# A change to a kernel

A Trainium2 kernel in raw Bass. Each change is traced through the code before it is run; then its result is given, and at the end why.

## The inputs

The reference program's inputs, by name, type and shape:

~~~text
x: float32 [3125, 64]
src: int32 [100000]
dst: int32 [100000]
edge_attr_32: float32 [100000, 32]
edge_attr_64: float32 [100000, 64]
edge_attr_9: float32 [100000, 9]
edge_weight: float32 [100000]
L0_gnn_Wq: float32 [64, 128]
L0_gnn_Cqk: float32 [64, 9, 128]
L0_gnn_Cv: float32 [64, 9, 128]
L0_gnn_k_w1: float32 [64, 64]
L0_gnn_k_b1: float32 [64]
L0_gnn_k_w2: float32 [64, 128]
L0_gnn_k_b2: float32 [128]
L0_gnn_v_w1: float32 [64, 64]
L0_gnn_v_b1: float32 [64]
L0_gnn_v_w2: float32 [64, 128]
L0_gnn_v_b2: float32 [128]
L0_gnn_W_out: float32 [128, 64]
L0_gnn_W_self: float32 [64, 64]
L0_gnn_gamma: float32 [64]
L0_gnn_beta: float32 [64]
L1_gnn_W_w: float32 [64, 64]
L1_gnn_W_b: float32 [64]
L1_gnn_attn_w: float32 [128, 4]
L1_gnn_attn_b: float32 [4]
L1_gnn_decay_rate: float32 [1]
L1_gnn_proj_w: float32 [256, 64]
L1_gnn_proj_b: float32 [64]
L1_gnn_ln_g: float32 [64]
L1_gnn_ln_b: float32 [64]
L2_gnn_W1: float32 [3, 64, 64]
L2_gnn_W2: float32 [3, 64, 64]
L2_gnn_gamma: float32 [3, 64]
L2_gnn_beta: float32 [3, 64]
L2_gnn_eps: float32 [3]
L3_gnn_W_msg1: float32 [160, 128]
L3_gnn_b_msg1: float32 [128]
L3_gnn_g_msg: float32 [128]
L3_gnn_be_msg: float32 [128]
L3_gnn_W_msg2: float32 [128, 128]
L3_gnn_b_msg2: float32 [128]
L3_gnn_W_upd1: float32 [192, 128]
L3_gnn_b_upd1: float32 [128]
L3_gnn_g_upd: float32 [128]
L3_gnn_be_upd: float32 [128]
L3_gnn_W_upd2: float32 [128, 64]
L3_gnn_b_upd2: float32 [64]
~~~

## The kernel

This version passes the check below. Parts that the changes do not touch are left out, as marked.

~~~python
from contextlib import ExitStack
import numpy as np
import concourse.bass as bass
from concourse import mybir
F32 = mybir.dt.float32
I32 = mybir.dt.int32
ALU = mybir.AluOpType
ACT = mybir.ActivationFunctionType
AX_X = mybir.AxisListType.X
P = 128
N, D, E = 3125, 64, 100000
NB = 25
NP = P * NB
PV = N // NB
SC = 512
CH = SC // P
T = 2 * -(-E // (2 * SC))
# ... lines 18 to 22 left out
HEADS1 = 4
# ... lines 24 to 26 left out
W1 = HEADS1 * D + HEADS1
# ... lines 28 to 34 left out
    def at(self, n):
        return n + self.base
    def passed(self, n):
        self.base += n
def known_ge(t, k):
    return t >= k if isinstance(t, int) else True
def known_lt(t, k):
    return t < k if isinstance(t, int) else True
def run_steps(eng, body, steps, before=0, after=0, first=4):
# ... lines 44 to 50 left out
def build(nc, a, out):
    with ExitStack() as top:
# ... lines 53 to 66 left out
        bank = [top.enter_context(nc.psum_tensor(f"bank{i}", [P, 512], F32)) for i in range(8)]
        names = {}
        def S(name):
            if name not in names:
                names[name] = Sem(nc, top, name)
            return names[name]
        ident = sb(top, "ident", [P, P])
# ... lines 74 to 125 left out
        def turn(jobs):
# ... lines 127 to 132 left out
            with nc.Block() as block:
                @block.tensor
                def _(pe):
                    for k, (src, dst, w, back, g, n) in enumerate(work):
                        if k >= 2:
                            pe.wait_ge(emptied.h, emptied.at(k - 1))
                        for j in range(n):
                            if back:
                                mm = nc.tensor.transpose(bank[k % 2][:, j * w:(j + 1) * w],
                                                         src[:, (g + j) * P:(g + j + 1) * P], ident[0:w, 0:w])
                            else:
                                mm = nc.tensor.transpose(bank[k % 2][0:w, j * P:(j + 1) * P],
# ... lines 145 to 157 left out
        def product_T(terms, m, dst, func=ACT.Copy):
            made, emptied = S("turned"), S("emptied")
            cuts = [(c, min(512, NP - c)) for c in range(0, NP, 512)]
            with nc.Block() as block:
                @block.tensor
                def _(pe):
                    for k, (c, n) in enumerate(cuts):
                        if k >= 2:
                            pe.wait_ge(emptied.h, emptied.at(k - 1))
                        for j, (lhsT, rhs) in enumerate(terms):
                            mm = nc.tensor.matmul(bank[k % 2][0:m, 0:n], lhsT, rhs[:, c:c + n],
# ... lines 169 to 177 left out
        def product_rows(terms, w, dst, bias=None):
# ... lines 179 to 181 left out
            with nc.Block() as block:
                @block.tensor
                def _(pe):
                    for k, (g, n) in enumerate(cuts):
                        if k >= 2:
                            pe.wait_ge(emptied.h, emptied.at(k - 1))
                        for b in range(n):
                            for j, (tform, weights) in enumerate(terms):
                                mm = nc.tensor.matmul(bank[k % 2][:, b * w:(b + 1) * w],
# ... lines 191 to 264 left out
        def prepare():
            ZW = EP * D // P // 16
            with ExitStack() as ctx:
# ... lines 268 to 278 left out
                before = sb(ctx, "before", [P, 2, NB])
# ... lines 280 to 293 left out
                with nc.Block() as block:
# ... lines 295 to 365 left out
                    def _(sp):
# ... lines 367 to 375 left out
                        sp.dma_start(rows1[EP:EP + 1, :], zero[0:1, 0:W1]).then_inc(sent.h, 16)
# ... lines 377 to 388 left out
        def gather_step(pool, t, par, i, what, steps, idx_in, slots_free, gathered):
            if not (known_ge(t, 0) and known_lt(t, steps)):
# ... lines 391 to 395 left out
            nc.gpsimd.sem_inc(S("pool_turn").h, 1)
            for dst, table, index in what(par):
                nc.gpsimd.indirect_dma_start(out=dst, out_offset=None, in_=table,
                                             in_offset=bass.IndirectOffsetOnAxis(ap=index, axis=0)
                                             ).then_inc(gathered[par].h, 16)
        def edges(d, t):
            return d[bass.ds(t * SC, SC)]
        def layer0_edges():
            with ExitStack() as ctx:
# ... lines 405 to 412 left out
                gx = sb(ctx, "gx", [P, 2, CH, 2 * D])
# ... lines 414 to 426 left out
                pd = sb(ctx, "pd", [P, 2, 2 * SC])
                pv = sb(ctx, "pv", [P, SC])
                num = sb(ctx, "num", [P, 2, SC])
                den = sb(ctx, "den", [P, 2, SC])
# ... lines 431 to 441 left out
                idx_in, ef_in, sh_in, rst_in = ([S(f"{n}{j}") for j in range(2)] for n in ("idx_in", "feat_in", "sh_in", "rst_in"))
                gathered, stored = ([S(f"{n}{j}") for j in range(2)] for n in ("gathered", "stored"))
                xT, qT, h_ps, hid_ok, wk_ps, wk_ok, wv_ps, wv_ok = (S(n) for n in (
                    "xT", "qT", "h_ps", "hid_ok", "wk_ps", "wk_ok", "wv_ps", "wv_ok"))
                z_ok, k_ps, v_ps, kw_ok, qk_ok, s_ps, mx_ok, arg_ok = (S(n) for n in (
                    "z_ok", "k_ps", "v_ps", "kw_ok", "qk_ok", "s_ps", "mx_ok", "arg_ok"))
                pd_ok, val_ok, pv_ok, scanned, o_ps, o_ok, tmp_ok, sub_ok = (S(n) for n in (
                    "pd_ok", "val_ok", "pv_ok", "scanned", "o_ps", "o_ok", "tmp_ok", "sub_ok"))
                def gathers(par):
                    for j in range(CH):
                        yield gx[:, par, j, :], tab_dup, idx[:, par, j:j + 1]
                    for j in range(CH):
                        yield gq[:, par, j, :], tab_q, idx[:, par, CH + j:CH + j + 1]
                with nc.Block() as block:
                    @block.sync
                    def _(sp):
                        def body(t, par, i):
                            if known_lt(t, T):
                                if known_ge(t, 2):
                                    sp.wait_ge(gathered[par].h, gathered[par].at(i * (16 * 2 * CH)))
# ... lines 462 to 469 left out
                                if known_ge(t, 2):
                                    sp.wait_ge(arg_ok.h, arg_ok.at(t - 1))
                                sp.dma_start(rst[:, par, :], edges(reset_add, t).partition_broadcast(P)).then_inc(rst_in[par].h, 16)
                            if known_ge(t, 3):
                                u = t - 3
                                sp.wait_ge(o_ok.h, o_ok.at(u + 1))
# ... lines 476 to 481 left out
                    def _(pool):
                        run_steps(pool, lambda t, par, i: gather_step(pool, t, par, i, gathers, T, idx_in, (xT, qT), gathered), T)
                    @block.tensor
                    def _(pe):
                        def heads_in(t, par, i):
# ... lines 487 to 490 left out
                            pe.wait_ge(gathered[par].h, gathered[par].at((i + 1) * (16 * 2 * CH)))
                            if known_ge(t, 1):
                                pe.wait_ge(z_ok.h, z_ok.at(t))
                            for c in range(CH):
                                mm = nc.tensor.transpose(bX[:, c * P:(c + 1) * P], gx[:, par, c, :], ident[:])
                            mm.then_inc(xT.h, 1)
                        def queries_in(t, par, i):
                            if known_ge(t, 1):
                                pe.wait_ge(qk_ok.h, qk_ok.at(t))
                            for c in range(CH):
                                mm = nc.tensor.transpose(bQ[:, c * P:(c + 1) * P], gq[:, par, c, :], ident[:])
                            mm.then_inc(qT.h, 1)
                        def contract(bankx, coef, par, pairs_of):
                            for j in pairs_of:
                                n = P if j < ZPAIRS - 1 else D
                                mm = nc.tensor.matmul(bankx[:], coef[0:n, j, :], z[0:n, par, j, :],
                                                      start=(j == 0), stop=(j == ZPAIRS - 1))
                            return mm
                        def body(t, par, i):
                            nxt = (t + 1, 1 - par, i + par)
                            mid = known_ge(t, 0) and known_lt(t, T)
                            if mid:
                                pe.wait_ge(hid_ok.h, hid_ok.at(t + 1))
                                if isinstance(t, int) and t == 1:
                                    pe.wait_ge(wv_ok.h, wv_ok.at(1))
                                if known_ge(t, 2):
                                    pe.wait_ge(o_ok.h, o_ok.at(t - 1))
                                nc.tensor.matmul(bW[:], w2[0:D, :], hid[0:D, par, :], start=True, stop=True).then_inc(wk_ps.h, 1)
                            if known_lt(t, T - 1):
                                heads_in(*nxt)
                            if mid:
                                pe.wait_ge(wk_ok.h, wk_ok.at(t + 1))
                                nc.tensor.matmul(bW[:], w2[D:P, :], hid[D:P, par, :], start=True, stop=True).then_inc(wv_ps.h, 1)
# ... lines 524 to 526 left out
                                contract(bK, ck, par, range(ZPAIRS)).then_inc(k_ps.h, 1)
                            if known_ge(t, 1):
                                pe.wait_ge(scanned.h, scanned.at(2 * t))
                                if known_ge(t, 2):
                                    pe.wait_ge(o_ok.h, o_ok.at(t - 1))
                                if mid:
                                    pe.wait_ge(wv_ok.h, wv_ok.at(t + 1))
                                for c in range(CH):
                                    nc.tensor.transpose(bO[:, c * P:(c + 1) * P], num[:, 1 - par, c * P:(c + 1) * P], ident[:])
                                for c in range(CH):
                                    mm = nc.tensor.transpose(bW[:, c * P:(c + 1) * P], den[:, 1 - par, c * P:(c + 1) * P], ident[:])
                                mm.then_inc(o_ps.h, 1)
                            if mid:
# ... lines 540 to 542 left out
                                pe.wait_ge(qk_ok.h, qk_ok.at(t + 1))
                                if known_ge(t, 1):
                                    pe.wait_ge(arg_ok.h, arg_ok.at(t))
                                nc.tensor.matmul(bS[:], headsum[:], qk[:], start=True, stop=True).then_inc(s_ps.h, 1)
                                contract(bV, cv, par, range(2, ZPAIRS)).then_inc(v_ps.h, 1)
                            if known_lt(t, T - 1):
# ... lines 549 to 551 left out
                    def _(act):
                        def body(t, par, i):
                            mid = known_ge(t, 0) and known_lt(t, T)
                            if mid:
                                act.wait_ge(wk_ps.h, wk_ps.at(t + 1))
# ... lines 557 to 559 left out
                            if known_lt(t, T - 1):
                                act.wait_ge(h_ps.h, h_ps.at(t + 2))
                                if known_ge(t, 1):
                                    act.wait_ge(wv_ps.h, wv_ps.at(t))
                                nc.scalar.activation(hid[:, 1 - par, :], bH[:], ACT.Relu, bias=b1[:]).then_inc(hid_ok.h, 1)
                            if mid:
                                act.wait_ge(wv_ps.h, wv_ps.at(t + 1))
# ... lines 567 to 569 left out
                            if known_ge(t, 1):
                                act.wait_ge(o_ps.h, o_ps.at(t))
                                if known_ge(t, 3):
                                    act.wait_ge(stored[1 - par].h, stored[1 - par].at((i - 1 + par) * 16))
                                nc.scalar.activation(o[:, 1 - par, :, 0:P], bO[:].rearrange("p (c w) -> p c w", w=P), ACT.Copy)
                                nc.scalar.activation(o[:, 1 - par, :, P:W0], bW[:].rearrange("p (c h r) -> p c h r", c=CH, h=HEADS0)[:, :, :, 0],
                                                     ACT.Copy).then_inc(o_ok.h, 1)
                            if mid:
                                act.wait_ge(arg_ok.h, arg_ok.at(t + 1))
                                if known_ge(t, 2):
                                    act.wait_ge(scanned.h, scanned.at(2 * (t - 1)))
                                nc.scalar.activation(pd[:, par, :], arg[:, par, :], ACT.Exp).then_inc(pd_ok.h, 1)
                        run_steps(act, body, T, before=1, after=1)
                    @block.vector
                    def _(dve):
                        nc.vector.memset(mx[:, 1, :], -BIG).then_inc(tmp_ok.h, 1)
                        nc.vector.memset(num[:, 1, :], 0.0).then_inc(tmp_ok.h, 1)
                        nc.vector.memset(den[:, 1, :], 0.0).then_inc(tmp_ok.h, 1)
                        dve.wait_ge(tmp_ok.h, tmp_ok.at(3))
                        tmp_ok.passed(3)
                        def body(t, par, i):
                            old = 1 - par
                            mid = known_ge(t, 0) and known_lt(t, T)
                            if known_lt(t, T - 1):
                                dve.wait_ge(xT.h, xT.at(t + 2))
                                dve.wait_ge(sh_in[old].h, sh_in[old].at((i + par + 1) * 32))
                                if known_ge(t, 1):
                                    dve.wait_ge(v_ps.h, v_ps.at(t))
# ... lines 598 to 601 left out
                            if known_ge(t, 1):
                                dve.wait_ge(pd_ok.h, pd_ok.at(t))
                                dve.wait_ge(val_ok.h, val_ok.at(t))
                                nc.vector.tensor_tensor(pv[:], pd[:, old, 0:SC], val[:, old, :], ALU.mult).then_inc(pv_ok.h, 1)
                                if known_ge(t, 3):
                                    dve.wait_ge(o_ps.h, o_ps.at(t - 2))
                                nc.vector.tensor_tensor_scan(den[:, old, :], pd[:, old, SC:2 * SC], pd[:, old, 0:SC],
                                                             den[:, par, SC - 1:SC], ALU.mult, ALU.add).then_inc(scanned.h, 1)
                                dve.wait_ge(pv_ok.h, pv_ok.at(t))
                                nc.vector.tensor_tensor_scan(num[:, old, :], pd[:, old, SC:2 * SC], pv[:],
                                                             num[:, par, SC - 1:SC], ALU.mult, ALU.add).then_inc(scanned.h, 1)
                            if mid:
                                dve.wait_ge(k_ps.h, k_ps.at(t + 1))
# ... lines 615 to 620 left out
                                nc.vector.tensor_tensor(qk[:], kw[:], bQ[:], ALU.mult).then_inc(qk_ok.h, 1)
# ... lines 622 to 624 left out
                                nc.vector.tensor_tensor_scan(mx[:, par, 1:SC + 1], rst[:, par, :], bS[:],
                                                             mx[:, old, SC:SC + 1], ALU.add, ALU.max).then_inc(mx_ok.h, 1)
                                dve.wait_ge(mx_ok.h, mx_ok.at(t + 1))
                                nc.vector.tensor_tensor(arg[:, par, SC:2 * SC], mx[:, par, 0:SC], rst[:, par, :], ALU.add).then_inc(sub_ok.h, 1)
                                nc.vector.tensor_tensor(arg[:, par, 0:SC], bS[:], mx[:, par, 1:SC + 1], ALU.subtract)
                                dve.wait_ge(sub_ok.h, sub_ok.at(t + 1))
                                nc.vector.tensor_tensor(arg[:, par, SC:2 * SC], arg[:, par, SC:2 * SC], mx[:, par, 1:SC + 1],
                                                        ALU.subtract).then_inc(arg_ok.h, 1)
                                dve.wait_ge(v_ps.h, v_ps.at(t + 1))
                                dve.wait_ge(wv_ok.h, wv_ok.at(t + 1))
                                nc.vector.tensor_tensor(val[:, par, :], wv[:], bV[:], ALU.mult).then_inc(val_ok.h, 1)
                        run_steps(dve, body, T, before=1, after=1)
                for j in range(2):
                    for s, n in ((idx_in, 16), (ef_in, 16), (sh_in, 32), (rst_in, 16), (gathered, 32 * CH), (stored, 16)):
                        s[j].passed(n * T2)
                for s in (xT, qT, h_ps, hid_ok, wk_ps, wk_ok, wv_ps, wv_ok, z_ok, k_ps, v_ps, kw_ok, qk_ok, s_ps,
                          mx_ok, arg_ok, pd_ok, val_ok, pv_ok, o_ps, o_ok, sub_ok):
                    s.passed(T)
                scanned.passed(2 * T)
        def layer1_edges():
            with ExitStack() as ctx:
                aw = sb(ctx, "aw", [P, HEADS1])
                lw = sb(ctx, "lw", [P, P])
                ab = sb(ctx, "ab", [P, 1])
                pick = sb(ctx, "pick1", [P, HEADS1])
                spread = sb(ctx, "spread1", [P, 2, P])
                idx = sb(ctx, "idx1", [P, 2, 2 * CH], I32)
                gx = sb(ctx, "gx1", [P, 2, CH, 2 * D])
                pair = sb(ctx, "pair1", [P, 2, SC])
                xs = sb(ctx, "xs1", [P, 2, SC])
                rst = sb(ctx, "rst1", [P, 2, SC])
                dec = sb(ctx, "dec1", [P, 2, SC])
                lr = sb(ctx, "lr1", [P, SC])
                sc = sb(ctx, "sc1", [P, SC])
                mx = sb(ctx, "mx1", [P, 2, SC + 1])
                run = sb(ctx, "run1", [P, SC])
                gap = sb(ctx, "gap1", [P, 2, SC])
                arg = sb(ctx, "arg1", [P, 2 * SC])
                pd = sb(ctx, "pd1", [P, 2, 2 * SC])
                pv = sb(ctx, "pv1", [P, 2, SC])
                num = sb(ctx, "num1", [P, 2, 2, SC])
                den = sb(ctx, "den1", [P, 2, SC])
                o = sb(ctx, "o1", [P, 2, CH, W1])
                load_all([(aw[0:D, :], a["attn_w"][D:2 * D, :]), (aw[D:P, :], a["attn_w"][0:D, :]), (pick[:], a["pick1"]),
                          (spread[:], a["spread1"].rearrange("r (g m) -> r g m", g=2))]
                         + [(ab[32 * h:32 * (h + 1), :], a["attn_b"][h:h + 1].partition_broadcast(32)) for h in range(HEADS1)])
                bA, bL, bP0, bD0, bP1, bD1, bO0, bO1 = bank
                idx_in, rst_in, dec_in, gathered, stored = ([S(f"{n}{j}") for j in range(2)] for n in (
# ... lines 673 to 680 stand in the diff
                    for j in range(CH):
                        yield gx[:, par, j, 0:D], tab_row, idx[:, par, CH + j:CH + j + 1]
                with nc.Block() as block:
                    @block.sync
                    def _(sp):
                        def body(t, par, i):
                            if known_lt(t, T):
                                if known_ge(t, 2):
                                    sp.wait_ge(gathered[par].h, gathered[par].at(i * (32 * CH)))
                                sp.dma_start(idx[:, par, :], a["idx"][bass.ds(t, 1)].rearrange("t p j -> p (t j)")).then_inc(idx_in[par].h, 16)
                                if known_ge(t, 2):
                                    sp.wait_ge(lr_ok.h, lr_ok.at(t - 1))
                                sp.dma_start(dec[:, par, :], edges(decay_row, t).partition_broadcast(P)).then_inc(dec_in[par].h, 16)
                                if known_ge(t, 2):
                                    sp.wait_ge(sub_ok.h, sub_ok.at(t - 1))
                                sp.dma_start(rst[:, par, :], edges(reset_add, t).partition_broadcast(P)).then_inc(rst_in[par].h, 16)
                            if known_ge(t, 4):
                                u = t - 4
                                sp.wait_ge(o_ok.h, o_ok.at(u + 1))
                                sp.dma_start(rows1[bass.ds(u * SC, SC), :].rearrange("(c p) w -> p c w", p=P),
                                             o[:, par, :, :]).then_inc(stored[par].h, 16)
                        run_steps(sp, body, T, after=4)
                        for j in range(2):
                            sp.wait_ge(stored[j].h, stored[j].at(16 * T2))
                    @block.gpsimd
                    def _(pool):
                        run_steps(pool, lambda t, par, i: gather_step(pool, t, par, i, gathers, T, idx_in, (aT,), gathered), T)
# ... lines 708 to 757 stand in the diff
                                if known_ge(t, 2):
                                    act.wait_ge(pv_ok.h, pv_ok.at(t - 1))
                                nc.scalar.activation(xs[0:D, par, :], pair[D:P, par, :], ACT.Copy)
                                nc.scalar.activation(xs[D:P, par, :], pair[D:P, par, :], ACT.Copy).then_inc(xs_ok.h, 1)
                            if known_lt(t, T - 1):
                                act.wait_ge(aT.h, aT.at(t + 2))
# ... lines 764 to 778 stand in the diff
                                    act.wait_ge(pd_ok.h, pd_ok.at(t))
                                nc.scalar.activation(arg[:, 0:SC], gap[:, par, :], ACT.Relu, scale=-1.0).then_inc(arg_ok.h, 1)
# ... lines 781 to 789 stand in the diff
                        for h in range(HEADS1):
                            ins = nc.vector.tensor_copy(lw[:, 32 * h:32 * (h + 1)], aw[:, h:h + 1].to_broadcast([P, 32]))
                        ins.then_inc(tmp_ok.h, 1)
                        nc.vector.memset(mx[:, 1], -BIG).then_inc(tmp_ok.h, 1)
                        nc.vector.memset(num[:, 1], 0.0).then_inc(tmp_ok.h, 1)
                        nc.vector.memset(den[:, 1], 0.0).then_inc(tmp_ok.h, 1)
# ... lines 796 to 807 stand in the diff
                                nc.vector.scalar_tensor_tensor(out=lr[:], in0=bL[:], scalar=ab[:], in1=dec[:, par, :],
                                                               op0=ALU.add, op1=ALU.mult).then_inc(lr_ok.h, 1)
                                nc.vector.tensor_copy(mx[:, par, 0:1], mx[:, old, SC:SC + 1])
                                dve.wait_ge(lr_ok.h, lr_ok.at(t + 1))
                                nc.vector.scalar_tensor_tensor(out=sc[:], in0=lr[:], scalar=0.2, in1=lr[:],
                                                               op0=ALU.mult, op1=ALU.max).then_inc(sc_ok.h, 1)
                                dve.wait_ge(rst_in[par].h, rst_in[par].at((i + 1) * 16))
                                dve.wait_ge(sc_ok.h, sc_ok.at(t + 1))
                                nc.vector.tensor_tensor_scan(mx[:, par, 1:SC + 1], rst[:, par, :], sc[:],
                                                             mx[:, old, SC:SC + 1], ALU.add, ALU.max).then_inc(mx_ok.h, 1)
# ... lines 818 to 831 stand in the diff
                        run_steps(dve, body, T, after=1)
                tmp_ok.passed(4)
# ... lines 834 to 840 stand in the diff
        def layer2_edges(layer):
            with ExitStack() as ctx:
                idx = sb(ctx, f"idx2_{layer}", [P, 2, 2 * CH], I32)
                gx = sb(ctx, f"gx2_{layer}", [P, 2, CH, 2 * D])
                keep = sb(ctx, f"keep2_{layer}", [P, 2, SC])
                sums = sb(ctx, f"sums2_{layer}", [P, 2, SC])
                o = sb(ctx, f"o2_{layer}", [P, 2, CH, 2 * D])
                idx_in, keep_in, gathered, stored = ([S(f"{n}{j}") for j in range(2)] for n in (
                    "idx_in", "rst_in", "gathered", "stored"))
                xT, scanned, o_ps, o_ok, tmp_ok = (S(n) for n in ("xT", "scanned", "o_ps", "o_ok", "tmp_ok"))
                def gathers(par):
                    for j in range(CH):
                        for half in range(2):
                            yield gx[:, par, j, half * D:(half + 1) * D], tab_row, idx[:, par, half * CH + j:half * CH + j + 1]
                with nc.Block() as block:
                    @block.sync
                    def _(sp):
                        def body(t, par, i):
                            if known_lt(t, T2):
                                if known_ge(t, 2):
                                    sp.wait_ge(gathered[par].h, gathered[par].at(i * (32 * CH)))
                                sp.dma_start(idx[:, par, :], a["idx_halves"][bass.ds(t, 1)].rearrange("t p j -> p (t j)")).then_inc(idx_in[par].h, 16)
                                if known_ge(t, 2):
                                    sp.wait_ge(scanned.h, scanned.at(t - 1))
                                sp.dma_start(keep[0:D, par, :], edges(keep_mul, t).partition_broadcast(D)).then_inc(keep_in[par].h, 16)
                                sp.dma_start(keep[D:P, par, :], edges(keep_mul, t + T2).partition_broadcast(D)).then_inc(keep_in[par].h, 16)
                            if known_ge(t, 3):
                                u = t - 3
                                sp.wait_ge(o_ok.h, o_ok.at(u + 1))
                                sp.dma_start(rows2[bass.ds(u * SC, SC), :].rearrange("(c p) w -> p c w", p=P),
                                             o[:, 1 - par, :, :]).then_inc(stored[1 - par].h, 16)
                        run_steps(sp, body, T2, after=3)
                        for j in range(2):
                            sp.wait_ge(stored[j].h, stored[j].at(8 * T2))
                    @block.gpsimd
                    def _(pool):
                        run_steps(pool, lambda t, par, i: gather_step(pool, t, par, i, gathers, T2, idx_in, (xT,), gathered), T2)
                    @block.tensor
                    def _(pe):
                        def body(t, par, i):
                            if known_lt(t, T2):
                                pe.wait_ge(gathered[par].h, gathered[par].at((i + 1) * (32 * CH)))
                                if known_ge(t, 2):
                                    pe.wait_ge(scanned.h, scanned.at(t - 1))
                                for c in range(CH):
                                    mm = nc.tensor.transpose(bank[par][:, c * P:(c + 1) * P], gx[:, par, c, :], ident[:])
                                mm.then_inc(xT.h, 1)
                            if known_ge(t, 1):
                                pe.wait_ge(scanned.h, scanned.at(t))
                                if known_ge(t, 3):
                                    pe.wait_ge(o_ok.h, o_ok.at(t - 2))
                                for c in range(CH):
                                    mm = nc.tensor.transpose(bank[3 - par][:, c * P:(c + 1) * P], sums[:, 1 - par, c * P:(c + 1) * P], ident[:])
                                mm.then_inc(o_ps.h, 1)
                        run_steps(pe, body, T2, after=1)
                    @block.vector
                    def _(dve):
                        nc.vector.memset(sums[:, 1, :], 0.0).then_inc(tmp_ok.h, 1)
                        dve.wait_ge(tmp_ok.h, tmp_ok.at(1))
                        def body(t, par, i):
                            dve.wait_ge(xT.h, xT.at(t + 1))
                            dve.wait_ge(keep_in[par].h, keep_in[par].at((i + 1) * 32))
                            if known_ge(t, 2):
                                dve.wait_ge(o_ps.h, o_ps.at(t - 1))
                            if known_ge(t, 1):
                                dve.wait_ge(scanned.h, scanned.at(t))
                            nc.vector.tensor_tensor_scan(sums[:, par, :], keep[:, par, :], bank[par][:],
                                                         sums[:, 1 - par, SC - 1:SC], ALU.mult, ALU.add).then_inc(scanned.h, 1)
                        run_steps(dve, body, T2)
                    @block.scalar
                    def _(act):
                        def body(t, par, i):
                            act.wait_ge(o_ps.h, o_ps.at(t + 1))
                            if known_ge(t, 2):
                                act.wait_ge(stored[par].h, stored[par].at(i * 16))
                            nc.scalar.activation(o[:, par, :, :], bank[2 + par][:].rearrange("p (c w) -> p c w", w=P),
                                                 ACT.Copy).then_inc(o_ok.h, 1)
                        run_steps(act, body, T2)
                tmp_ok.passed(1)
                for j in range(2):
                    for s, n in ((idx_in, 16), (keep_in, 32), (gathered, 32 * CH), (stored, 16)):
                        s[j].passed(n * T2 // 2)
                for s in (xT, scanned, o_ps, o_ok):
                    s.passed(T2)
        def layer3_edges():
            EF = 32
            with ExitStack() as ctx:
# ... lines 928 to 933 left out
                gx = sb(ctx, "gx3", [P, 2, CH, 2 * D])
# ... lines 935 to 937 left out
                pair = sb(ctx, "pair3", [P, 2, SC])
# ... lines 939 to 948 left out
                with nc.Block() as block:
                    @block.vector
                    def _(dve):
# ... lines 952 to 958 left out
                        chain(dve, nc.vector.memset(pair[D:P, 1, :], 0.0))
                bA, bH, bT, bO = (bank[2 * k:2 * k + 2] for k in range(4))
                idx_in, ea_in, hold_in, keep_in, dst_in, gathered, stored = ([S(f"{n}{j}") for j in range(2)] for n in (
                    "idx_in", "feat_in", "hold_in", "rst_in", "sh_in", "gathered", "stored"))
                aT, src_ok, dst_ok, h_ps, sq_ok, ssum_ok, var_ok, rstd_ok, nrm_ok = (S(n) for n in (
                    "xT", "hid_ok", "z_ok", "h_ps", "wk_ok", "v_ps", "wv_ok", "pd_ok", "kw_ok"))
                t_ps, si_ok, scanned, o_ps, o_ok = (S(n) for n in ("k_ps", "pv_ok", "scanned", "o_ps", "o_ok"))
                def gathers(par):
                    for j in range(CH):
                        yield gx[:, par, j, 0:D], tab_row, idx[:, par, j:j + 1]
                with nc.Block() as block:
                    @block.sync
                    def _(sp):
                        def body(t, par, i):
                            old = 1 - par
                            if known_lt(t, T - 1):
                                if known_ge(t, 1):
                                    sp.wait_ge(gathered[old].h, gathered[old].at((i + par) * (16 * CH)))
                                sp.dma_start(idx[:, old, :], a["idx"][bass.ds(t + 1, 1)].rearrange("t p j -> p (t j)")).then_inc(idx_in[old].h, 16)
                                if known_ge(t, 1):
                                    sp.wait_ge(aT.h, aT.at(t))
                                    nc.sync.sem_inc(S("sp_turn").h, 1)
                                sp.dma_start(gx[:, old, :, D:2 * D], dst_first[bass.ds(t * SC + SC, SC), :].rearrange("(c p) w -> p c w", p=P)
                                             ).then_inc(dst_in[old].h, 16)
                                if known_ge(t, 1):
                                    sp.wait_ge(dst_ok.h, dst_ok.at(t))
                                    nc.sync.sem_inc(S("sp_turn").h, 1)
                                sp.dma_start(hold[D:P, old, :], edges(keep_mul, t + 1).partition_broadcast(D)).then_inc(hold_in[old].h, 16)
                            if known_ge(t, 0) and known_lt(t, T):
                                if known_ge(t, 2):
                                    sp.wait_ge(h_ps.h, h_ps.at(t - 1))
                                    nc.sync.sem_inc(S("sp_turn").h, 1)
                                sp.dma_start(ea[0:EF, par, :], a["ea"][:, bass.ds(t * SC, SC)]).then_inc(ea_in[par].h, 16)
                            if known_ge(t, 3):
                                u = t - 3
                                if known_ge(t, 5):
                                    sp.wait_ge(scanned.h, scanned.at(t - 4))
                                sp.dma_start(keep[:, old, :], edges(keep_mul, u).partition_broadcast(P)).then_inc(keep_in[old].h, 16)
                            if known_ge(t, 5):
                                u = t - 5
                                sp.wait_ge(o_ok.h, o_ok.at(u + 1))
# ... lines 1000 to 1002 left out
                        for u in (T - 2, T - 1):
                            sp.wait_ge(o_ok.h, o_ok.at(u + 1))
# ... lines 1005 to 1009 left out
                    def _(pool):
                        def body(t, par, i):
                            old = 1 - par
                            gather_step(pool, t, par, i, gathers, T, idx_in, (aT,), gathered)
# ... lines 1014 to 1020 left out
                    def _(pe):
                        def body(t, par, i):
                            old = 1 - par
                            if known_lt(t, T - 1):
                                pe.wait_ge(gathered[old].h, gathered[old].at((i + par + 1) * (16 * CH)))
# ... lines 1026 to 1029 left out
                                for c in range(CH):
                                    mm = nc.tensor.transpose(bA[old][:, c * P:(c + 1) * P], gx[:, old, c, :], ident[:])
                                mm.then_inc(aT.h, 1)
                            if known_ge(t, 2) and known_lt(t, T + 2):
# ... lines 1034 to 1036 left out
                                for c in range(CH):
                                    mm = nc.tensor.transpose(bT[par][:, c * P:(c + 1) * P], nrm[:, par, c * P:(c + 1) * P], ident[:])
                                mm.then_inc(t_ps.h, 1)
                            if known_ge(t, 0) and known_lt(t, T):
# ... lines 1041 to 1045 left out
                                for c in range(CH):
                                    cut_c = slice(c * P, (c + 1) * P)
                                    nc.tensor.matmul(bH[par][:, cut_c], pair[:, par, cut_c], wab[:], start=True, stop=False)
                                    mm = nc.tensor.matmul(bH[par][:, cut_c], ea[:, par, cut_c], wc[:], start=False, stop=True)
                                mm.then_inc(h_ps.h, 1)
                            if known_ge(t, 3):
                                pe.wait_ge(scanned.h, scanned.at(t - 2))
                                if known_ge(t, 5):
                                    pe.wait_ge(o_ok.h, o_ok.at(t - 4))
                                for c in range(CH):
                                    mm = nc.tensor.transpose(bO[old][:, c * P:(c + 1) * P], sums[:, old, c * P:(c + 1) * P], ident[:])
                                mm.then_inc(o_ps.h, 1)
                        run_steps(pe, body, T, before=1, after=3, first=6)
                    @block.scalar
                    def _(act):
                        def body(t, par, i):
                            old = 1 - par
                            if known_ge(t, 1) and known_lt(t, T + 1):
# ... lines 1064 to 1067 left out
                            if known_ge(t, 4):
                                act.wait_ge(o_ps.h, o_ps.at(t - 3))
                                if known_ge(t, 6):
                                    act.wait_ge(stored[par].h, stored[par].at((i - 2) * 16))
                                nc.scalar.activation(o[:, par, :, :], bO[par][:].rearrange("p (c w) -> p c w", w=P), ACT.Copy).then_inc(o_ok.h, 1)
                            if known_lt(t, T - 1):
                                act.wait_ge(aT.h, aT.at(t + 2))
                                if known_ge(t, 1):
                                    act.wait_ge(h_ps.h, h_ps.at(t))
                                nc.scalar.activation(pair[0:D, old, :], bA[old][0:D, :], ACT.Copy).then_inc(src_ok.h, 1)
                            if known_ge(t, 2) and known_lt(t, T + 2):
                                act.wait_ge(t_ps.h, t_ps.at(t - 1))
                                if known_ge(t, 4):
                                    act.wait_ge(scanned.h, scanned.at(t - 3))
# ... lines 1082 to 1084 left out
                    def _(dve):
                        def body(t, par, i):
                            old = 1 - par
                            if known_ge(t, 2) and known_lt(t, T + 2):
# ... lines 1089 to 1094 left out
                            if known_ge(t, 1) and known_lt(t, T + 1):
# ... lines 1096 to 1101 left out
                            if known_lt(t, T - 1):
                                dve.wait_ge(aT.h, aT.at(t + 2))
# ... lines 1104 to 1108 left out
                                nc.vector.tensor_tensor_scan(pair[D:P, old, :], hold[D:P, old, :], bA[old][D:P, :],
                                                             pair[D:P, par, SC - 1:SC], ALU.mult, ALU.add).then_inc(dst_ok.h, 1)
                            if known_ge(t, 3):
                                dve.wait_ge(si_ok.h, si_ok.at(t - 2))
                                dve.wait_ge(keep_in[old].h, keep_in[old].at((i + par - 1) * 16))
                                if known_ge(t, 5):
                                    dve.wait_ge(o_ps.h, o_ps.at(t - 4))
                                if known_ge(t, 4):
                                    dve.wait_ge(scanned.h, scanned.at(t - 3))
                                nc.vector.tensor_tensor_scan(sums[:, old, :], keep[:, old, :], si[:, old, :],
                                                             sums[:, par, SC - 1:SC], ALU.mult, ALU.add).then_inc(scanned.h, 1)
                        run_steps(dve, body, T, before=1, after=3, first=6)
                for j in range(2):
                    for s, n in ((idx_in, 16), (ea_in, 16), (hold_in, 16), (keep_in, 16), (dst_in, 16), (gathered, 16 * CH), (stored, 16)):
                        s[j].passed(n * T2)
                for s in (aT, src_ok, dst_ok, h_ps, sq_ok, ssum_ok, var_ok, rstd_ok, nrm_ok, t_ps, si_ok, scanned, o_ps, o_ok):
# ... lines 1125 to 1309 left out
    before = np.concatenate([np.full(1, -1, dst.dtype), dst[:-1]])
# ... lines 1311 to 1350 left out
~~~

## The check

Each version is built for the chip and then run in the instruction-level simulator with its race detector on. The run must end, and the outputs must be finite and agree with the reference within bounds. A version can fail by a data race, a semaphore race, a deadlock, NaN or inf, wrong values, a read of memory that it has not written, or a refusal by the build. The simulator fills memory that was never written with NaN and refuses most reads of bytes that still belong to an earlier tile.

## Change 1, to the kernel above

~~~diff
--- before.py
+++ after.py
@@ -673,8 +673,8 @@
                     "idx_in", "rst_in", "feat_in", "gathered", "stored"))
                 aT, pair_ok, xs_ok, l_ps, lr_ok, sc_ok, mx_ok, sub_ok, arg_ok, gap_ok = (S(n) for n in (
                     "xT", "hid_ok", "wk_ok", "s_ps", "wv_ok", "kw_ok", "mx_ok", "sub_ok", "arg_ok", "val_ok"))
-                pd_ok, f_ps, pv_ok, den_ok, scanned, o_ps, o_ok, tmp_ok = (S(n) for n in (
-                    "pd_ok", "k_ps", "pv_ok", "qk_ok", "scanned", "o_ps", "o_ok", "tmp_ok"))
+                pd_ok, p_ps, d_ps, pv_ok, den_ok, scanned, den_ps, dn_ok, o_ps, o_ok, tmp_ok = (S(n) for n in (
+                    "pd_ok", "k_ps", "v_ps", "pv_ok", "qk_ok", "scanned", "wk_ps", "wv_ps", "o_ps", "o_ok", "tmp_ok"))
                 def gathers(par):
                     for j in range(CH):
                         yield gx[:, par, j, D:2 * D], tab_row, idx[:, par, j:j + 1]
@@ -708,50 +708,56 @@
                     @block.tensor
                     def _(pe):
                         pe.wait_ge(tmp_ok.h, tmp_ok.at(1))
-                        def turn_in(t, par, i):
-                            pe.wait_ge(gathered[par].h, gathered[par].at((i + 1) * (32 * CH)))
-                            if known_ge(t, 1):
-                                pe.wait_ge(pair_ok.h, pair_ok.at(t))
-                            for c in range(CH):
-                                mm = nc.tensor.transpose(bA[:, c * P:(c + 1) * P], gx[:, par, c, :], ident[:])
-                            mm.then_inc(aT.h, 1)
                         def body(t, par, i):
                             old = 1 - par
-                            if known_ge(t, 0) and known_lt(t, T):
-                                pe.wait_ge(pair_ok.h, pair_ok.at(t + 1))
-                                if isinstance(t, int) and t in (1, 2):
-                                    pe.wait_ge(lr_ok.h, lr_ok.at(t))
-                                if known_ge(t, 3):
-                                    pe.wait_ge(o_ok.h, o_ok.at(t - 2))
-                                nc.tensor.matmul(bL[:], lw[:], pair[:, par, :], start=True, stop=True).then_inc(l_ps.h, 1)
-                            if known_ge(t, 1) and known_lt(t, T + 1):
-                                pe.wait_ge(pd_ok.h, pd_ok.at(t))
-                                if known_ge(t, 2):
-                                    pe.wait_ge(scanned.h, scanned.at(2 * (t - 1)))
-                                for g, bp, bd in ((0, bP0, bD0), (1, bP1, bD1)):
-                                    nc.tensor.matmul(bp[:], spread[:, g, :], pd[:, old, 0:SC], start=True, stop=True)
-                                    mm = nc.tensor.matmul(bd[:], spread[:, g, :], pd[:, old, SC:2 * SC], start=True, stop=True)
-                                mm.then_inc(f_ps.h, 1)
                             if known_lt(t, T - 1):
-                                turn_in(t + 1, old, i + par)
+                                pe.wait_ge(gathered[old].h, gathered[old].at((i + par + 1) * (32 * CH)))
+                                if known_ge(t, 0):
+                                    pe.wait_ge(pair_ok.h, pair_ok.at(t + 1))
+                                for c in range(CH):
+                                    mm = nc.tensor.transpose(bA[:, c * P:(c + 1) * P], gx[:, old, c, :], ident[:])
+                                mm.then_inc(aT.h, 1)
                             if known_ge(t, 2):
-                                pe.wait_ge(scanned.h, scanned.at(2 * (t - 1)))
                                 pe.wait_ge(den_ok.h, den_ok.at(t - 1))
                                 if known_lt(t, T):
                                     pe.wait_ge(lr_ok.h, lr_ok.at(t + 1))
+                                else:
+                                    pe.wait_ge(dn_ok.h, dn_ok.at(t - 2))
+                                for c in range(CH):
+                                    mm = nc.tensor.matmul(bL[:, c * HEADS1:(c + 1) * HEADS1], den[:, par, c * P:(c + 1) * P], pick[:],
+                                                          start=True, stop=True)
+                                mm.then_inc(den_ps.h, 1)
+                                pe.wait_ge(scanned.h, scanned.at(2 * (t - 1)))
                                 if known_ge(t, 3):
                                     pe.wait_ge(o_ok.h, o_ok.at(t - 2))
-                                for c in range(CH):
-                                    nc.tensor.matmul(bL[:, c * HEADS1:(c + 1) * HEADS1], den[:, par, c * P:(c + 1) * P], pick[:],
-                                                     start=True, stop=True)
                                 for g, b in ((0, bO0), (1, bO1)):
                                     for c in range(CH):
                                         mm = nc.tensor.transpose(b[:, c * P:(c + 1) * P], num[:, par, g, c * P:(c + 1) * P], ident[:])
                                 mm.then_inc(o_ps.h, 1)
+                            if known_lt(t, T - 1):
+                                pe.wait_ge(pair_ok.h, pair_ok.at(t + 2))
+                                if known_ge(t, 0):
+                                    pe.wait_ge(lr_ok.h, lr_ok.at(t + 1))
+                                if known_ge(t, 2):
+                                    pe.wait_ge(dn_ok.h, dn_ok.at(t - 1))
+                                nc.tensor.matmul(bL[:], lw[:], pair[:, old, :], start=True, stop=True).then_inc(l_ps.h, 1)
+                            if known_ge(t, 0) and known_lt(t, T):
+                                pe.wait_ge(pd_ok.h, pd_ok.at(t + 1))
+                                if known_ge(t, 1):
+                                    pe.wait_ge(pv_ok.h, pv_ok.at(t))
+                                for g, bp in ((0, bP0), (1, bP1)):
+                                    mm = nc.tensor.matmul(bp[:], spread[:, g, :], pd[:, par, 0:SC], start=True, stop=True)
+                                mm.then_inc(p_ps.h, 1)
+                                for g, bd in ((0, bD0), (1, bD1)):
+                                    if known_ge(t, 1):
+                                        pe.wait_ge(scanned.h, scanned.at(2 * t - 1 + g))
+                                    mm = nc.tensor.matmul(bd[:], spread[:, g, :], pd[:, par, SC:2 * SC], start=True, stop=True)
+                                mm.then_inc(d_ps.h, 1)
                         run_steps(pe, body, T, before=1, after=2)
                     @block.scalar
                     def _(act):
                         def body(t, par, i):
+                            old = 1 - par
                             mid = known_ge(t, 0) and known_lt(t, T)
                             if mid:
                                 act.wait_ge(pair_ok.h, pair_ok.at(t + 1))
@@ -764,15 +770,13 @@
                                 if known_ge(t, 1):
                                     act.wait_ge(l_ps.h, l_ps.at(t))
                                     act.wait_ge(xs_ok.h, xs_ok.at(t))
-                                nc.scalar.activation(pair[:, 1 - par, :], bA[:], ACT.Copy).then_inc(pair_ok.h, 1)
+                                nc.scalar.activation(pair[:, old, :], bA[:], ACT.Copy).then_inc(pair_ok.h, 1)
                             if known_ge(t, 2):
-                                act.wait_ge(o_ps.h, o_ps.at(t - 1))
+                                act.wait_ge(den_ps.h, den_ps.at(t - 1))
                                 if known_ge(t, 4):
                                     act.wait_ge(stored[par].h, stored[par].at((i - 1) * 16))
-                                nc.scalar.activation(o[:, par, :, 2 * P:W1], bL[:, 0:CH * HEADS1].rearrange("p (c w) -> p c w", w=HEADS1), ACT.Copy)
-                                for g, b in ((0, bO0), (1, bO1)):
-                                    ins = nc.scalar.activation(o[:, par, :, g * P:(g + 1) * P], b[:].rearrange("p (c w) -> p c w", w=P), ACT.Copy)
-                                ins.then_inc(o_ok.h, 1)
+                                nc.scalar.activation(o[:, par, :, 2 * P:W1], bL[:, 0:CH * HEADS1].rearrange("p (c w) -> p c w", w=HEADS1),
+                                                     ACT.Copy).then_inc(dn_ok.h, 1)
                             if mid:
                                 act.wait_ge(gap_ok.h, gap_ok.at(t + 1))
                                 if known_ge(t, 1):
@@ -781,9 +785,14 @@
                                 nc.scalar.activation(arg[:, SC:2 * SC], gap[:, par, :], ACT.Relu).then_inc(arg_ok.h, 1)
                                 act.wait_ge(arg_ok.h, arg_ok.at(2 * t + 2))
                                 if known_ge(t, 2):
-                                    act.wait_ge(f_ps.h, f_ps.at(t - 1))
+                                    act.wait_ge(d_ps.h, d_ps.at(t - 1))
                                     act.wait_ge(den_ok.h, den_ok.at(t - 1))
                                 nc.scalar.activation(pd[:, par, :], arg[:], ACT.Exp, scale=-1.0).then_inc(pd_ok.h, 1)
+                            if known_ge(t, 2):
+                                act.wait_ge(o_ps.h, o_ps.at(t - 1))
+                                for g, b in ((0, bO0), (1, bO1)):
+                                    ins = nc.scalar.activation(o[:, par, :, g * P:(g + 1) * P], b[:].rearrange("p (c w) -> p c w", w=P), ACT.Copy)
+                                ins.then_inc(o_ok.h, 1)
                         run_steps(act, body, T, before=1, after=2)
                     @block.vector
                     def _(dve):
@@ -796,12 +805,6 @@
                         dve.wait_ge(tmp_ok.h, tmp_ok.at(4))
                         def body(t, par, i):
                             old = 1 - par
-                            if known_ge(t, 1):
-                                dve.wait_ge(pd_ok.h, pd_ok.at(t))
-                                if known_ge(t, 3):
-                                    dve.wait_ge(o_ps.h, o_ps.at(t - 2))
-                                nc.vector.tensor_tensor_scan(den[:, old, :], pd[:, old, SC:2 * SC], pd[:, old, 0:SC],
-                                                             den[:, par, SC - 1:SC], ALU.mult, ALU.add).then_inc(den_ok.h, 1)
                             if known_ge(t, 0) and known_lt(t, T):
                                 dve.wait_ge(l_ps.h, l_ps.at(t + 1))
                                 dve.wait_ge(dec_in[par].h, dec_in[par].at((i + 1) * 16))
@@ -818,14 +821,24 @@
                                 dve.wait_ge(mx_ok.h, mx_ok.at(t + 1))
                                 nc.vector.tensor_tensor(run[:], mx[:, par, 0:SC], rst[:, par, :], ALU.add).then_inc(sub_ok.h, 1)
                                 dve.wait_ge(sub_ok.h, sub_ok.at(t + 1))
+                                if known_ge(t, 2):
+                                    dve.wait_ge(arg_ok.h, arg_ok.at(2 * (t - 1)))
                                 nc.vector.tensor_tensor(gap[:, par, :], sc[:], run[:], ALU.subtract).then_inc(gap_ok.h, 1)
                             if known_ge(t, 1):
-                                dve.wait_ge(f_ps.h, f_ps.at(t))
+                                dve.wait_ge(pd_ok.h, pd_ok.at(t))
+                                if known_ge(t, 3):
+                                    dve.wait_ge(o_ps.h, o_ps.at(t - 2))
+                                nc.vector.tensor_tensor_scan(den[:, old, :], pd[:, old, SC:2 * SC], pd[:, old, 0:SC],
+                                                             den[:, par, SC - 1:SC], ALU.mult, ALU.add).then_inc(den_ok.h, 1)
+                                dve.wait_ge(p_ps.h, p_ps.at(t))
                                 dve.wait_ge(xs_ok.h, xs_ok.at(t))
+                                if known_ge(t, 2):
+                                    dve.wait_ge(scanned.h, scanned.at(2 * (t - 1)))
                                 for g, bp in ((0, bP0), (1, bP1)):
                                     ins = nc.vector.tensor_tensor(pv[:, g, :], bp[:], xs[:, old, :], ALU.mult)
                                 ins.then_inc(pv_ok.h, 1)
                                 dve.wait_ge(pv_ok.h, pv_ok.at(t))
+                                dve.wait_ge(d_ps.h, d_ps.at(t))
                                 for g, bd in ((0, bD0), (1, bD1)):
                                     nc.vector.tensor_tensor_scan(num[:, old, g, :], bd[:], pv[:, g, :],
                                                                  num[:, par, g, SC - 1:SC], ALU.mult, ALU.add).then_inc(scanned.h, 1)
@@ -834,7 +847,7 @@
                 for j in range(2):
                     for s, n in ((idx_in, 16), (dec_in, 16), (rst_in, 16), (gathered, 32 * CH), (stored, 16)):
                         s[j].passed(n * T2)
-                for s in (aT, pair_ok, xs_ok, l_ps, lr_ok, sc_ok, mx_ok, sub_ok, gap_ok, pd_ok, f_ps, pv_ok, den_ok, o_ps, o_ok):
+                for s in (aT, pair_ok, xs_ok, l_ps, lr_ok, sc_ok, mx_ok, sub_ok, gap_ok, pd_ok, p_ps, d_ps, pv_ok, den_ok, den_ps, dn_ok, o_ps, o_ok):
                     s.passed(T)
                 scanned.passed(2 * T)
                 arg_ok.passed(2 * T)
~~~

### Trace

1. The diff, hunk by hunk.
- Names: `f_ps` goes. `p_ps` (k_ps), `d_ps` (v_ps), `den_ps` (wk_ps) and `dn_ok` (wv_ps) arrive.
- PE: the body becomes A (transposes into bA, step t+1), B (den into bL, num into bO0/bO1, step t-2), C (logits into bL, step t+1), D (bP, then bD, step t).
- ACT: the den copy signals `dn_ok`; the pd guard uses `d_ps`; the num copies into `o` move after the exp.
- DVE: the den scan moves behind gap; waits on `arg_ok`, `p_ps`, `scanned` and `d_ps` are added.
- Tail: the `passed(T)` list takes the new names.

2. Semaphore names. Do any two layer1 variables share a name? The list reads xT, hid_ok, wk_ok, s_ps, wv_ok, kw_ok, mx_ok, sub_ok, arg_ok, val_ok, pd_ok, k_ps, v_ps, pv_ok, qk_ok, scanned, wk_ps, wv_ps, o_ps, o_ok, tmp_ok: all distinct. Layer0 passes wk_ps, wv_ps and v_ps by T, so their bases are right on entry. Increments in layer1: `p_ps` and `d_ps` for t = 0..T-1, `den_ps` and `dn_ok` for t = 2..T+1, T each. The tail passes T for all four, so layer3's use of v_ps and k_ps starts at the right base.

3. First trips on PE. At t=-1, par=1, old=0, i=-1: A waits `gathered[0]` at (i+par+1)=1 full step, transposes and gives aT=1. ACT at t=-1 copies to pair[0], pair_ok=1. C waits `pair_ok.at(1)` and gives l_ps=1. At t=0, A waits pair_ok 1 before bA is rewritten; C waits pair_ok 2 and lr_ok 1; D waits pd_ok 1. DVE reaches lr_ok 1 from l_ps 1 and goes on to gap_ok 1. ACT at t=0 needs aT 2 (given by A) and gap_ok 1, then gives pd_ok 1. Nothing circular.

4. bL, shared by logits and den sums. Middle trip t=10: C at t=9 wrote step 10, l_ps=11. B at t=10 waits `lr_ok.at(11)`, DVE's read of step 10, then writes den for step 8, den_ps=9. C waits `dn_ok.at(9)`, ACT's read of that, then writes step 11. DVE reads bL only after l_ps=12. At t=T-1, B waits lr_ok T. At t=T, `dn_ok.at(T-2)` covers step T-3's sums, written at T-1; at t=T+1 it is T-1. Could ACT and DVE read the bank together? ACT's read ends before C may write, and DVE's next read follows C. Each bank handover is covered, which matters because the Trainium skill's PSUM page says two engines on one bank and quadrant collide whichever bytes they touch.

5. bP and bD. D at t=10 waits `pv_ok.at(10)`, meaning step 9's products are read out of bP. bD0 waits scanned 2*10-1=19: steps 0..8 give 18, and g=0 of step 9 gives 19. bD1 waits 20. Each scan increments `scanned` inside the g loop on one engine, so the odd value names bD0's reader exactly. DVE reads bP after p_ps and bD after d_ps; each increment sits on the later matmul of its pair, and the tensor engine page says matmuls complete in program order.

6. pd. ACT at t overwrites step t-2. Readers: both D matmul groups, closed by `d_ps.at(t - 1)` since the p matmuls precede the d ones; and the den scan, closed by `den_ok.at(t - 1)`. `arg` is single: the wait for `pd_ok.at(t)` precedes its rewrite and stays.

7. gap. The den scan with its pd_ok wait used to stand ahead of it. Does gap[par] now overrun ACT's reads of step t-2? `arg_ok` rises twice per step, so after step t-2 it is 2(t-1), the value waited for. At t=2 that is 2, step 0's pair. Both increments come from ACT in order.

8. den on DVE. In body t the scan reads den[par], written in body t-1. The Trainium skill warns that the DRAIN after every DVE op does not make a same-engine read-after-write safe. Between them stands `dve.wait_ge(pv_ok.h, pv_ok.at(t - 1))` of body t-1; pv_ok sits on an operation behind the den scan in a strict FIFO, and many operations of the next step also lie between. The first read uses the memset, closed by tmp_ok 4. Overwriting step t-3's den needs o_ps t-2; its den matmuls stand ahead of that on PE.

9. num carried value and pv. The former cover was f_ps, which carried PE's scanned wait. p_ps no longer carries it, but DVE now waits `scanned.at(2 * (t - 1))` before pv: step t-2's num scans are complete, so the initial value is fresh. pv rewriting is behind the same wait. The first body, t=1, uses memset num.

10. xs and pair. xs[par] waits pv_ok t-1, the product of step t-2. pair[old], holding step t-1, is rewritten after l_ps t and xs_ok t; C of body t-2 gave l_ps t. C for step t+1 waits pair_ok t+2. Closed.

11. `o`. At t the den columns for step t-2 are written after `stored[par].at((i - 1) * 16)`; t=4, i=2 gives 16, step 0's store. The num columns follow later on the same strict FIFO engine and carry `o_ok`. Could SP store before the den columns land? It waits o_ok u+1, on an activation behind the den copy on ACT. PE rewrites bO after o_ok t-2, ACT's read of step t-3.

12. Cycle check, body t. B needs DVE body t-1 (which uses PE D of t-2) and lr_ok t+1, whose l_ps came from C of t-1. C needs ACT's pair copy and den copy of body t, which use A and B of body t. D needs ACT's exp, whose gap_ok comes from DVE's first half. DVE's second half needs pd_ok t, p_ps t and d_ps t from D of t-1, then frees pv_ok t and scanned 2t for D of t. ACT's last part needs o_ps t-1, given by B earlier. B's o_ok t-2 comes from ACT body t-1, whose gap_ok t needs nothing past C of t-2. The store that ACT awaits, step t-4, needs o_ok t-3, from ACT body t-2. All edges point backwards.

13. End and loop. At t=T, B needs den_ok T-1; at T+1 den_ok T and scanned 2T, both from DVE body T. ACT runs to T+1 and gives o_ok T, SP to T+3. The body of run_steps is left out; its argument lists here are unchanged, and the largest new threshold is 3, within the existing threshold of 4 for stored.

14. Forecast: no access was found open and no wait circular. The riskiest new access is the den matmul in bL between two logit products; `lr_ok.at(t + 1)` before it and `dn_ok.at(t - 1)` after it close it. The check should be passed.

Verdict before the run: it passes the check (chance of passing: 90 in 100).

### Result

The version passed the check.

## Why change 1 passed

A near version failed with a data race:

~~~text
PsumBankConflict: PSUM bank conflict (core 0): Activation READ(bank1) and the earlier PE WRITE(bank1) both use PSUM bank 1, partitions 0-31, and nothing orders them: the earlier instruction is PE instruction #10152 and engine Activation is only synchronized with PE instructions through #10140.
Prior Instruction I-3344 :  PE Matmult out=[dt.float32@bank1_set+12:[[512, 128], [1, 4]]] in=[dt.float32@pick1_set:[[4, 128], [1, 4]], dt.float32@den1_set+896:[[1024, 128], [1, 128]]] start_tensor_calc=True stop_tensor_calc=True tile_size=(128, 128) tile_position=(0, 0)  update:S[wk_ps]++1
[cut]
~~~

From that version to this one:

~~~diff
--- before.py
+++ after.py
@@ -722,4 +722,6 @@
                                 if known_lt(t, T):
                                     pe.wait_ge(lr_ok.h, lr_ok.at(t + 1))
+                                else:
+                                    pe.wait_ge(dn_ok.h, dn_ok.at(t - 2))
                                 for c in range(CH):
                                     mm = nc.tensor.matmul(bL[:, c * HEADS1:(c + 1) * HEADS1], den[:, par, c * P:(c + 1) * P], pick[:],
~~~

The weak place is the tail, where `bL` takes den sums with no logits between them. Up to body T-2, C waits `dn_ok.at(t - 1)` before its logits, and the next den matmuls follow DVE's read, `lr_ok.at(t + 1)`. C stops after T-2, so in bodies T and T+1 the only direct wait on ACT's read is the `else` line, `pe.wait_ge(dn_ok.h, dn_ok.at(t - 2))`.

The near version differs only by that line. In its message `den1_set+896` is 512+384, slot 1, c=3; `update:S[wk_ps]` is `den_ps`. Slot 1 is body T+1, as T is even. #10140 fits body T's last den matmul: 8 num transposes and 4 den matmuls later is #10152. The ACT read is then likely body T's copy of step T-2's sums.

Without the line, the other PE waits of body T+1 (`den_ok` T, `scanned` 2T, `o_ok` T-1) stand as follows: the first two reach back only to the exp of ACT's body T-1, and the second and third come after the den matmuls. Body T was still covered, by D's wait for `pd_ok` T in body T-1. With the line, T+1 waits for `dn_ok` T-1, that very copy. The rule is the PSUM page's, bank and quadrant, and the message applies it.

On a chip. No chip run of this version is shown, and a pass in the simulator leaves that open.

The trace in hindsight. The forecast was right. Step 4 decided it: it ran `dn_ok` through the tail, T-2 at t=T and T-1 at t=T+1, the values the near version lacks. Step 14 names the waits around the den matmul between two logit products as the riskiest place; the near version shows the exposed one is the `else` wait of body T+1, which step 4 had closed. Step 13 rested on the left-out body of `run_steps`. The result settles its tail counts and step 12's search for a cycle, in the simulator.

To carry over. When two kinds of result share a PSUM bank and one kind stops before the loop's last bodies, recheck which wait still orders the other kind's rewrite after the last read, in each tail body separately.
